# A change to a kernel

A Trainium2 kernel in raw Bass. Each change is traced through the code before it is run; then its result is given, and at the end why.

## The inputs

From the reference program:

~~~python
kernel_name = 'mk_xattn_ffn_d4_seqx_r4_7d67ff'
~~~

The reference program's inputs, by name, type and shape:

~~~text
x: float32 [8, 256, 256]
ctx_1024: float32 [8, 256, 256]
mask_BxS2_bk0: bool [8, 256]
L0_xattn_rms_scale: float32 [256]
L0_xattn_q_w: float32 [4, 256, 64]
L0_xattn_kv_w: float32 [2, 1, 256, 64]
L0_xattn_out_w: float32 [4, 64, 256]
L0_ffn_Wg: float32 [256, 8]
L0_ffn_W1: float32 [8, 256, 512]
L0_ffn_b1: float32 [8, 512]
L0_ffn_W2: float32 [8, 512, 256]
L0_ffn_b2: float32 [8, 256]
L1_xattn_Wq: float32 [256, 256]
L1_xattn_bq: float32 [256]
L1_xattn_Wk: float32 [256, 256]
L1_xattn_bk: float32 [256]
L1_xattn_Wv: float32 [256, 256]
L1_xattn_bv: float32 [256]
L1_xattn_Wo: float32 [256, 256]
L1_xattn_bo: float32 [256]
L1_ffn_gate_W: float32 [256, 8]
L1_ffn_gate_b: float32 [8]
L1_ffn_W1: float32 [8, 256, 512]
L1_ffn_b1: float32 [8, 512]
L1_ffn_W2: float32 [8, 512, 256]
L1_ffn_b2: float32 [8, 256]
L1_ffn_ln_gamma: float32 [256]
L1_ffn_ln_beta: float32 [256]
L2_xattn_ig_kernel: float32 [768, 4]
L2_xattn_ig_bias: float32 [4]
L2_xattn_fg_kernel: float32 [768, 4]
L2_xattn_fg_bias: float32 [4]
L2_xattn_outnorm_weight: float32 [4, 64]
L2_ffn_W_r: float32 [256, 256]
L2_ffn_W_k: float32 [256, 256]
L2_ffn_W_v: float32 [256, 256]
L2_ffn_mu_r: float32 [256]
L2_ffn_mu_k: float32 [256]
L3_xattn_Wq: float32 [256, 256]
L3_xattn_bq: float32 [256]
L3_xattn_Wk: float32 [256, 256]
L3_xattn_bk: float32 [256]
L3_xattn_Wv: float32 [256, 256]
L3_xattn_bv: float32 [256]
L3_xattn_Wo: float32 [256, 256]
L3_xattn_bo: float32 [256]
L3_ffn_router_w: float32 [8, 256]
L3_ffn_router_b: float32 [8]
L3_ffn_W: float32 [8, 256, 512]
L3_ffn_V: float32 [8, 256, 512]
L3_ffn_W_out: float32 [8, 512, 256]
~~~

## The kernel

This version passes the check below. Parts that the changes do not touch are left out, as marked.

~~~python
from contextlib import ExitStack
import numpy as np
import concourse.bass as bass
from concourse import mybir
F32 = mybir.dt.float32
BF16 = mybir.dt.bfloat16
I32 = mybir.dt.int32
U32 = mybir.dt.uint32
U8 = mybir.dt.uint8
ALU = mybir.AluOpType
ACT = mybir.ActivationFunctionType
AX = mybir.AxisListType
P = 128
B, S, D = 8, 256, 256
TPB = S // P
# ... lines 16 to 18 left out
E, H = 8, 512
HC = H // P
R = 128
TILES = 2 * B * S // R + E
CAPACITY = 512
CONST = {}
# ... lines 25 to 27 left out
    CONST[_name] = (_at, _at + _width)
    _at += _width
CONSTS = _at
PRIMED = 1
MINUS_ONES = float(np.array([0xBF80BF80], np.uint32).view(np.float32)[0])
def prime(eng, *sems):
    for sem in sems:
        eng.sem_inc(sem, PRIMED)
# ... lines 36 to 41 left out
    def sem(n):
        made.append(nc.alloc_semaphore(name + n))
        return made[-1]
    return sem
class Chain:
    def __init__(self, eng, sem, base=0):
        self.eng, self.sem, self.base, self.n = eng, sem, base, 0
    def __call__(self, ins):
        self.n += 1
        ins.then_inc(self.sem, 1)
        self.eng.wait_ge(self.sem, self.base + self.n)
def bcast(ap, n):
    return ap.unsqueeze(2).to_broadcast([ap.shape[0], ap.shape[1], n])
def layer_norm_stats(vector, X, stats, moments, var_eps, stats_done, ready, eps=LN_EPS):
# ... lines 56 to 84 left out
def after(eng, sem, count):
    if count > 0:
        eng.wait_ge(sem, count)
def mha_block(nc, G, layer, ctx_t, rt):
    HEADS, DH = 16, D // 16
# ... lines 90 to 93 left out
    X, PS, name = G.X, G.PS, layer + "_"
    w, vec, w_landed = G.weights["w_" + layer], G.weights["v_" + layer], G.landed[layer]
    with ExitStack() as ctx:
        sb = lambda n, shape, dt=F32: ctx.enter_context(nc.sbuf_tensor(name + n, shape, dt))
        sem = semaphores(nc, ctx, name)
# ... lines 99 to 128 left out
        block = ctx.enter_context(nc.Block())
# ... lines 130 to 132 left out
        def _(sync):
            for b in range(B):
                after(sync, v_done, b - 1)
                sync.dma_start(ctxT[:, b % 2, :, :], ctx_t[b].rearrange("(c p) n -> p c n", p=P)).then_inc(ctx_landed[b % 2], 16)
        @block.gpsimd
        def _(pool):
            layer_norm_root(pool, G, rstd, var_eps, var_ready, rstd_ready)
            pool.wait_ge(rstd_ready, 1)
            pool.wait_ge(w_landed, 16 * 2)
            for b in range(B + 3):
                if b < B:
                    after(pool, xT_done, b)
                    for i in range(TPB):
                        t = TPB * b + i
                        ins = pool.tensor_scalar(xn[:, i, :], X[:, t, :], moments[:, t, 0:1], rstd[:, t:t + 1],
                                                 ALU.subtract, ALU.mult)
                    ins.then_inc(xn_ready, 1)
                    pool.wait_ge(xn_ready, b + 1)
                    x = X[:, TPB * b:TPB * (b + 1), :]
                    pool.tensor_tensor(x, x, bo.unsqueeze(1).to_broadcast([P, TPB, D]), ALU.add).then_inc(bo_added, 1)
                if b >= 4:
                    rt.root(pool, b - 4)
                    rt.normalize(pool, b - 4)
                if b >= 5:
                    rt.scatter(pool, b - 5)
        @block.scalar
        def _(act):
# ... lines 160 to 221 left out
        def _(vector):
            if G.moments_made:
                vector.sem_inc(var_ready, 1)
# ... lines 225 to 240 left out
            def maximum(n):
                g = n // 4
                _, p, row = place(n % HEADS)
# ... lines 244 to 294 left out
        def _(pe):
# ... lines 296 to 325 left out
            def project_v(b):
                to = ps_q if b else ps_o
# ... lines 328 to 462 left out
REGION = CAP_TILES * R
SPARE = E * REGION
TOKENS = B * S
ROW = D + 8
TOK, TO, SHARE = D, D + 1, D + 2
LATER = 2 * ROW
class Dispatch:
    def __init__(self, nc, G, ctx, name, layer, joint, capacity=None):
        sb = lambda n, shape, dt=F32: ctx.enter_context(nc.sbuf_tensor(name + n, shape, dt))
        sem = semaphores(nc, ctx, name)
        self.G, self.joint, self.capacity = G, joint, capacity
# ... lines 474 to 482 left out
        self.expert = sb("expert", [P, NT, 2])
# ... lines 484 to 490 left out
        self.tiles, self.tiles_i = sb("tiles", [P, self.W, E]), sb("tiles_i", [P, self.W, E], I32)
        self.first = sb("first", [P, self.W, E])
        self.bounds = sb("bounds", [P, self.W, 3, E], I32)
# ... lines 494 to 501 left out
        self.padded = [[sem(f"padded{n}{e}_") for e in range(E)] for n in range(self.W)]
# ... lines 503 to 528 left out
    def normalize(self, eng, b):
        eng.wait_ge(self.rstd_ready, b + 1)
# ... lines 531 to 534 left out
    def turn(self, pe, b):
        to = self.turned_in[b % len(self.turned_in)]
# ... lines 537 to 551 left out
        at, n = {"rank": (0, TPB * self.W * E), "total": (64, self.W * E)}[part]
        return self.counts_in[:, at:at + n]
    def route(self, pe, b):
        to = self.small(b, "logits")
# ... lines 556 to 589 left out
    def count(self, pe, b):
        which = slice(2, 3) if self.joint else slice(0, 2)
        of = lambda t: self.chosen[:, b % 2, t, which, :].rearrange("p k e -> p (k e)")
        n = self.W * E
        rank, total = self.small(b, "rank"), self.small(b, "total")
        before, ones = self.G.const("before"), self.G.const("ones")
# ... lines 596 to 600 left out
        pe.matmul(total, ones, of(0), start=True, stop=False)
        pe.matmul(total, ones, of(1), start=False, stop=True).then_inc(self.counted, 1)
    def place(self, vector, b):
# ... lines 604 to 617 left out
        if self.joint:
            vector.tensor_copy(self.src[:, pair, TO:TO + 1], self.expert[:, pair, 0:1])
        else:
            second = self.slot[:, pair, 1:2]
            vector.tensor_scalar(self.src[:, pair, TO:TO + 1], second, 2.0, 1.0, ALU.mult, ALU.add)
# ... lines 623 to 628 left out
    def scatter(self, pool, b):
        pool.wait_ge(self.placed, b + 1)
        for t in (TPB * b, TPB * b + 1):
            for k in range(2):
                rows = self.G.rows[0 if self.joint or k == 0 else 1]
                pool.indirect_dma_start(rows[:, :], bass.IndirectOffsetOnAxis(self.slots[:, t, k:k + 1], 0),
# ... lines 635 to 638 left out
    def rows(self, n):
        rows = self.G.rows[n]
        return rows.rearrange("(n k) d -> n (k d)", k=2) if n else rows
    def bound(self, vector):
        chain = lambda ins: self.chain(vector, ins)
        region = self.G.const("region").unsqueeze(1).to_broadcast([P, self.W, E])
        tiles, first = self.tiles[:, :, :], self.first[:, :, :]
        vector.wait_ge(self.counts_read, B)
        vector.tensor_copy(self.bounds[:, :, 2, :], self.running[:, :, :]).then_inc(self.ends_ready, 1)
        chain(vector.tensor_tensor(tiles, self.running[:, :, :], region, ALU.subtract))
        if self.capacity:
            chain(vector.tensor_scalar(tiles, tiles, float(self.capacity), None, ALU.min))
        chain(vector.tensor_scalar(tiles, tiles, float(R - 1), 1.0 / R, ALU.add, ALU.mult))
        chain(vector.tensor_scalar(self.tiles_i[:, :, :], tiles, -0.498, None, ALU.add))
        chain(vector.tensor_scalar(tiles, self.tiles_i[:, :, :], 1.0, None, ALU.max))
        for k in range(self.W):
            ins = vector.tensor_tensor_scan(self.first[:, k, :], self.G.const("ones")[:, 0:E], self.tiles[:, k, :], 0.0,
                                            ALU.mult, ALU.add)
        chain(ins)
        vector.tensor_copy(self.bounds[:, :, 0, :], first)
        chain(vector.tensor_tensor(first, first, tiles, ALU.subtract))
        chain(vector.scalar_tensor_tensor(out=tiles, in0=region, scalar=1.0 / R, in1=first, op0=ALU.mult, op1=ALU.subtract))
        vector.tensor_copy(self.bounds[:, :, 1, :], tiles).then_inc(self.bounds_ready, 1)
# ... lines 662 to 677 stand in the diff
    WB = 3
    HALVES = ((0, 1), (2, 3))
    X, PS = G.X, G.PS
    with ExitStack() as ctx:
        sb = lambda m, shape, dt=F32: ctx.enter_context(nc.sbuf_tensor(name + m, shape, dt))
        sem = semaphores(nc, ctx, name)
        routed = rt.routed
        rt.in_banks([PS[0], PS[1]], [PS[2], PS[3]], PS[4])
        up = [[sb(f"up{q}{i}", [P, DC, H]) for i in range(UP)] for q in range(WB)]
        down = [sb(f"down{q}", [P, HC, D]) for q in range(WB)]
# ... lines 688 to 695 stand in the diff
        share, kept = sb("share", [P, 2, NT]), sb("kept", [P, NT, 2])
        took = sb("took", [P, NT, 2, D])
        gamma_beta = sb("gamma_beta", [P, 2, D])
# ... lines 699 to 702 left out
        shifted, weight_ready, share_s = sem("shifted"), sem("weight_ready"), sem("shares")
        took_landed = [sem(f"took{t}_landed") for t in range(NT)]
        added, stats_done = [sem("first_added"), sem("both_added")], sem("stats_done")
        z_ready, z_root, scaled, gained, out_stored = sem("z_ready"), sem("z_root"), sem("scaled"), sem("gained"), sem("out_stored")
        shifted_x = sem("shifted_x")
# ... lines 708 to 715 stand in the diff
        def each_expert(ends, body):
            for e in range(E):
                body(e, ends[e - 1] if e else 0, ends[e])
            return ends[-1]
# ... lines 720 to 725 stand in the diff
            pool.tensor_tensor(took[:, pair, 1, :], took[:, pair, 1, :],
                               gamma_beta[:, 0, :].unsqueeze(1).to_broadcast([P, TPB, D]), ALU.mult).then_inc(gained, 1)
# ... lines 728 to 777 left out
        @block.sync
        def _(sync):
            if biases is not None:
                sync.dma_start(b1[:, :, :].rearrange("p e c -> p (e c)"), biases[0]).then_inc(biases_landed, 16)
                sync.dma_start(b2[:, :, :].rearrange("p e d -> p (e d)"), biases[1]).then_inc(biases_landed, 16)
            if BOOST:
                sync.dma_start(gamma_beta[:, :, :].rearrange("p i d -> p (i d)"), affine).then_inc(affine_landed, 16)
            sync.wait_ge(rt.ends_ready, 1)
            rt.pad(sync, 0, pads[0], (0,))
            sync.wait_ge(rt.bounds_ready, 1)
            for p, at in enumerate(passes):
                prime(sync, at.x_landed)
# ... lines 790 to 797 stand in the diff
                    sync.wait_ge(rt.padded[p][e], 16)
                    rows = rows_of(sync, p, e) if e else first
                    with sync.Fori(lo, hi) as j:
                        sync.wait_ge(at.xT_ready, PRIMED + j)
                        sync.dma_start(xt[:, 0:width[p]], rows(j)).then_inc(at.x_landed, 16)
# ... lines 803 to 809 stand in the diff
                    continue
                sync.dma_start(took[:, t, :, :].rearrange("p k d -> p (k d)"),
                               G.yout[2 * P * t:2 * P * (t + 1), :].rearrange("(p k) d -> p (k d)", k=2)).then_inc(took_landed[t], 16)
# ... lines 813 to 818 left out
            sync.wait_ge(passes[-1].x_landed, PRIMED + 16 * count + 16)
            sync.sem_inc(went_on, 1)
# ... lines 821 to 827 stand in the diff
                rt.scatter(pool, B - 1)
            else:
# ... lines 830 to 832 left out
                    if step >= 3:
                        rt.scatter(pool, step - 3)
# ... lines 835 to 864 stand in the diff
                    pool.wait_ge(z_ready, b + 1)
                    pool.tensor_tensor(z_rstd[:, pair], z_var[:, pair], G.mhalf(TPB), ALU.pow).then_inc(z_root, 1)
# ... lines 867 to 869 left out
        @block.scalar
        def _(act):
# ... lines 872 to 878 left out
            for b in range(routed, B):
                rt.turned(act, b)
                if BOOST:
                    rt.weigh(act, b)
            act.wait_ge(rt.ends_ready, 1)
            rt.pad(act, 0, pads[0], range(1, 5))
            if not BOOST:
# ... lines 886 to 890 left out
            for p, at in enumerate(passes):
                prime(act, at.gate_ready)
                if not GLU:
                    prime(act, at.hT_ready[0])
                ends = ends_of(act, p)
                def expert(e, lo, hi):
                    n = E * p + e
                    if n + WB - 1 < E * len(passes):
                        if e:
                            act.wait_ge(at.y_done, PRIMED + lo)
                        elif p:
                            act.wait_ge(passes[0].y_done, PRIMED + count)
                        load(n + WB - 1)
                    with act.Fori(lo, hi) as j:
# ... lines 905 to 909 left out
                        else:
                            for m in HALVES[0]:
                                ins = act.activation(hT[:, m, :], ps_h[0][:, m * R:(m + 1) * R], ACT.Relu,
                                                     bias=b1[:, e, m:m + 1])
                            ins.then_inc(at.hT_ready[0], 1)
# ... lines 915 to 928 stand in the diff
                    if 1 <= step <= B:
                        rt.normalize(vector, step - 1)
                    if 2 <= step <= B + 1:
                        rt.choose(vector, step - 2)
                    if step >= 3:
                        rt.place(vector, step - 3)
# ... lines 935 to 941 stand in the diff
                                     ALU.subtract).then_inc(shifted, 1)
            if capacity:
                shares(vector.scalar_tensor_tensor(out=kept[:, :, :], in0=rt.expert[:, :, :], scalar=-float(REGION),
                                                   in1=rt.slot[:, :, :], op0=ALU.mult, op1=ALU.add))
                shares(vector.tensor_scalar(kept[:, :, :], kept[:, :, :], float(capacity), None, ALU.is_lt))
            def share_out():
                vector.wait_ge(weight_ready, 1)
                shares(vector.tensor_reduce(total[:, :], weight[:, :, :] if over_all else weight[:, :, 0:2], AX.X, ALU.add))
                shares(vector.reciprocal(total[:, :], total[:, :]))
                for k in range(2):
                    ins = vector.tensor_tensor(share[:, k, :], weight[:, :, k], total[:, :], ALU.mult)
                shares(ins)
                if capacity:
                    for k in range(2):
                        ins = vector.tensor_tensor(share[:, k, :], share[:, k, :], kept[:, :, k], ALU.mult)
                    shares(ins)
            if not GLU:
                vector.wait_ge(biases_landed, 32)
            for p, at in enumerate(passes):
                prime(vector, at.xT_ready, at.hT_ready[1], at.y_ready, at.gated, at.marked, at.based, at.summed)
                if GLU:
                    prime(vector, at.hT_ready[0])
                ends = ends_of(vector, p)
# ... lines 965 to 968 left out
                def marked(j):
                    vector.wait_ge(at.x_landed, PRIMED + 16 * j + 16)
                    vector.tensor_copy(marks[:, bass.ds(j, 1), :].rearrange("p o k -> p (o k)"), xt[:, TOK:TOK + 4]).then_inc(at.marked, 1)
                    if p:
                        based(j)
                def based(j):
                    if not isinstance(j, int):
                        vector.wait_ge(at.y_ready, PRIMED + j - 1)
                    vector.scalar_tensor_tensor(out=base[:, bass.ds(j % 2, 1), :].rearrange("p o d -> p (o d)"),
                                                in0=xt[:, ROW:ROW + D], scalar=xt[:, SHARE:SHARE + 1], in1=xt[:, 0:D],
                                                op0=ALU.mult, op1=ALU.add).then_inc(at.based, 1)
                marked(0)
                xT_of(0)
                if not BOOST:
                    share_out()
                def expert(e, lo, hi):
                    with vector.Fori(lo, hi) as j:
                        if GLU:
                            flat = lambda a: a[:, :, :].rearrange("p c r -> p (c r)")
                            vector.wait_ge(at.gate_ready, PRIMED + j + 1)
                            vector.wait_ge(at.y_done, PRIMED + j)
# ... lines 990 to 992 left out
                            for i, (m, _) in enumerate(HALVES):
                                part = flat(hT)[:, m * R:(m + 2) * R]
                                vector.tensor_tensor(part, ps_h[0][:, m * R:(m + 2) * R], part, ALU.mult).then_inc(at.hT_ready[i], 1)
                        else:
                            if p:
                                marked(j + 1)
                            vector.wait_ge(at.h_done, PRIMED + 2 * j + 2)
                            for m in HALVES[1]:
                                ins = vector.tensor_scalar(hT[:, m, :], ps_h[1][:, (m - 2) * R:(m - 1) * R],
                                                           b1[:, e, m:m + 1], 0.0, ALU.add, ALU.max)
                            ins.then_inc(at.hT_ready[1], 1)
# ... lines 1004 to 1030 stand in the diff
                combine(vector)
        @block.tensor
        def _(pe):
            pe.wait_ge(rt.w_landed, 32)
            if routed:
                rt.count(pe, B - 2)
                rt.turn(pe, B - 1)
                rt.route(pe, B - 1)
                rt.count(pe, B - 1)
            for step in () if routed else range(1, B + 4):
# ... lines 1041 to 1044 left out
                if 3 <= step <= B + 2:
                    rt.count(pe, step - 3)
            pe.wait_ge(rt.bounds_ready, 1)
            for p, at in enumerate(passes):
                prime(pe, at.xT_done, at.h_done, at.y_done)
                ends = ends_of(pe, p)
                def transposes(j):
                    pe.wait_ge(at.x_landed, PRIMED + 16 * j + 16)
                    pe.wait_ge(at.xT_ready, PRIMED + j)
                    for c in range(DC):
                        to = ps_t[:, c * R:(c + 1) * R]
                        if p:
                            pe.matmul(to, xt[:, c * P:(c + 1) * P], G.const("ident"), start=True, stop=False)
                            ins = pe.matmul(to, xt[:, ROW + c * P:ROW + (c + 1) * P], half[:, :], start=False, stop=True)
                        else:
                            ins = pe.transpose(to, xt[:, c * P:(c + 1) * P], G.const("ident"))
                    ins.then_inc(at.xT_done, 1)
                transposes(0)
                def expert(e, lo, hi):
# ... lines 1064 to 1066 left out
                    with pe.Fori(lo, hi) as j:
                        pe.wait_ge(at.xT_ready, PRIMED + j + 1)
                        for i in reversed(range(UP)):
                            for m in range(HC):
                                into = ps_h[i][:, m * R:(m + 1) * R] if GLU else ps_h[m // 2][:, m % 2 * R:(m % 2 + 1) * R]
# ... lines 1072 to 1077 left out
                        pe.wait_ge(at.y_ready, PRIMED + j)
# ... lines 1079 to 1082 left out
                        ins.then_inc(at.y_done, 1)
# ... lines 1084 to 1086 left out
        rt = Dispatch(nc, G, ctx, "r0_", "route0", True)
# ... lines 1088 to 1091 left out
    rt.routed = B - 1
def l1(nc, G, a):
    with ExitStack() as ctx:
        rt = Dispatch(nc, G, ctx, "r1_", "route1", False)
# ... lines 1096 to 1099 left out
        rt = Dispatch(nc, G, ctx, "r3_", "route3", True, CAPACITY)
# ... lines 1101 to 1105 left out
def l0_attention(nc, G, a):
    HEADS, DH = 4, 64
# ... lines 1108 to 1111 left out
    X, PS, name = G.X, G.PS, "a0_"
    with ExitStack() as ctx:
        sb = lambda n, shape, dt=F32: ctx.enter_context(nc.sbuf_tensor(name + n, shape, dt))
        sem = semaphores(nc, ctx, name)
# ... lines 1116 to 1146 left out
        block = ctx.enter_context(nc.Block())
        @block.gpsimd
        def _(pool):
            step = Chain(pool, root_s)
            half = G.mhalf(NT)
            pool.wait_ge(var_ready, 1)
            step(pool.tensor_tensor(rstd[:, :], var_eps[:, :], half, ALU.pow))
            step(pool.tensor_tensor(xf[:, :], rstd[:, :], rstd[:, :], ALU.mult))
            step(pool.tensor_tensor(xf[:, :], xf[:, :], moments[:, :, 1], ALU.mult))
            step(pool.tensor_scalar(xf[:, :], xf[:, :], RMS_EPS, None, ALU.add))
            step(pool.tensor_tensor(xf[:, :], xf[:, :], half, ALU.pow))
            pool.tensor_tensor(xf[:, :], xf[:, :], rstd[:, :], ALU.mult).then_inc(root_ready, 1)
            pool.wait_ge(c_sq_ready, 1)
            pool.tensor_tensor(cf[:, :], c_sq[:, :], half, ALU.pow).then_inc(root_ready, 1)
        @block.scalar
        def _(act):
            prime(act, xnT_ready, v_ready, prob_ready)
            def x_turned(b, q):
                act.wait_ge(xT_done, PRIMED + b + 1)
                act.wait_ge(v_done, PRIMED + b)
                act.copy(xnT[:, :, :].rearrange("p c s -> p (c s)"), ps_x[:, :])
                act.copy(cnT[:, :, :].rearrange("p c s -> p (c s)"), ps_q[:, :]).then_inc(xnT_ready, 1)
            def values(b, q):
                act.wait_ge(v_done, PRIMED + b + 1)
                if not isinstance(b, int) or b >= 2:
                    act.wait_ge(pv_done, PRIMED + GB * (b - 1))
                act.copy(vaug[:, q, :, 0:DH], ps_q[:, 0:TPB * DH].rearrange("p (k v) -> p k v", v=DH)).then_inc(v_ready, 1)
            def exponents(b, q, g, before):
                if isinstance(b, int) and b == B:
                    return
                act.wait_ge(max_ready, PRIMED + GB * b + g + 1)
                if before is not None or g >= 2:
                    act.wait_ge(probT_done, PRIMED + GB * b + g - 1)
                for i in range(2):
                    ins = act.activation(prob[:, g % 2, i, :], masked[:, g % 2, i, :], ACT.Exp,
                                         bias=nmax[:, g % 2, i:i + 1], scale=-1.0)
                ins.then_inc(prob_ready, 1)
            act.wait_ge(G.mask_landed, 16)
            act.copy(kept[:, :, :], G.mask[:, :, :]).then_inc(kept_ready, 1)
            act.wait_ge(ones_ready, 1)
            over_batches(act, {1: x_turned, 3: values}, exponents, GB, {})
        @block.vector
        def _(vector):
# ... lines 1190 to 1254 left out
            def pair(b, q, g, before):
                if not isinstance(b, int) or b < B:
# ... lines 1257 to 1260 left out
                    vector.tensor_tensor(m, ps_s[:, :].rearrange("p (h s) -> p h s", s=S),
                                         floor[:, bass.ds(b, 1), :].to_broadcast([P, 2, S]), ALU.max).then_inc(masked_ready, 1)
# ... lines 1263 to 1281 left out
        def _(pe):
# ... lines 1283 to 1377 left out
def l2_attention(nc, G, a):
    HEADS, DH = 4, 64
# ... lines 1380 to 1383 left out
    X, PS, name = G.X, G.PS, "a2_"
    BIG = 3.0e38
    with ExitStack() as ctx:
        sb = lambda n, shape, dt=F32: ctx.enter_context(nc.sbuf_tensor(name + n, shape, dt))
        sem = semaphores(nc, ctx, name)
# ... lines 1389 to 1419 left out
        block = ctx.enter_context(nc.Block())
        @block.sync
        def _(sync):
            sync.dma_start(ctxT[:, :, :, :].rearrange("p b c s -> p (b c) s"),
                           a["ctxT"].rearrange("b (c p) s -> p (b c) s", p=P)).then_inc(ctx_landed, 16)
        @block.gpsimd
        def _(pool):
# ... lines 1427 to 1468 left out
        def _(act):
            prime(act, decay_ready, square_ready)
            act.wait_ge(abs_ready, 1)
            act.activation(soft[:, :, :], soft[:, :, :], ACT.Exp, scale=-1.0).then_inc(act_s, 1)
            act.wait_ge(act_s, 1)
            act.activation(soft[:, :, :], soft[:, :, :], ACT.Ln, bias=1.0).then_inc(soft_ready, 1)
            act.wait_ge(cols_done, 1)
            rows_of = lambda i: ps_c[:, i * NT * HEADS:(i + 1) * NT * HEADS]
            act.activation(cols[:, 1, :, :].rearrange("p t n -> p (t n)"), rows_of(1), ACT.Exp, scale=-1.0)
            act.mul(cols[:, 0, :, :].rearrange("p t n -> p (t n)"), rows_of(0), -1.0).then_inc(cols_ready, 1)
            def exponents(b, q, n, before):
                if isinstance(b, int) and b == B:
                    return
                act.wait_ge(expo_ready, PRIMED + HEADS * b + n + 1)
                if before is not None or n >= 2:
                    act.wait_ge(cT_ready, PRIMED + HEADS * b + n - 1)
                act.activation(decay[:, n % 2, :], expo[:, n % 2, :], ACT.Exp).then_inc(decay_ready, 1)
            def squares(b, q):
                act.wait_ge(h_ready, PRIMED + b + 1)
                act.activation(square[:, :, :], h[:, :, :], ACT.Square).then_inc(square_ready, 1)
            over_batches(act, {}, exponents, HEADS, {1: squares})
        @block.vector
        def _(vector):
# ... lines 1492 to 1502 left out
            def x_turned(b):
                vector.wait_ge(xT_done, PRIMED + b + 1)
                vector.tensor_copy(xnT[:, bass.ds(b, 1), :, :].rearrange("p o c s -> p (o c s)"), ps_x[:, :]).then_inc(xnT_ready, 1)
# ... lines 1506 to 1581 left out
            def variance(b, q):
# ... lines 1583 to 1586 left out
                vector.sem_inc(chain_s, 1)
# ... lines 1588 to 1592 left out
        def _(pe):
# ... lines 1594 to 1675 left out
def l2_ffn(nc, G, a):
    X, PS, name = G.X, G.PS, "f2_"
    with ExitStack() as ctx:
        sb = lambda n, shape, dt=F32: ctx.enter_context(nc.sbuf_tensor(name + n, shape, dt))
        sem = semaphores(nc, ctx, name)
# ... lines 1681 to 1696 left out
        block = ctx.enter_context(nc.Block())
        @block.sync
        def _(sync):
            for i in range(3):
                sync.dma_start(w[:, i, :, :], a["w_mix"][i].rearrange("(c p) n -> p c n", p=P)).then_inc(landed, 16)
            sync.dma_start(mu[:, :, :].rearrange("p i c -> p (i c)"), a["mu_mix"]).then_inc(landed, 16)
        @block.gpsimd
        def _(pool):
            layer_norm_root(pool, G, rstd, var_eps, var_ready, rstd_ready)
        @block.scalar
        def _(act):
            prime(act, xnT_ready, relu_s, act_ready, recep_ready)
            act.wait_ge(zero_ready, 1)
            def x_turned(b, q):
                act.wait_ge(xT_done, PRIMED + b + 1)
                act.wait_ge(mixed_ready, PRIMED + 2 * b)
                act.copy(xnT[:, q, :, 1:S + 1], PS[q][:, :].rearrange("p (c s) -> p c s", s=S)).then_inc(xnT_ready, 1)
            def body(b, q, more):
                act.wait_ge(k_done, PRIMED + b + 1)
                act.wait_ge(v_done, PRIMED + b)
                k = act_k[:, q, :, :].rearrange("p c s -> p (c s)")
                act.activation(k, PS[2 + q][:, :], ACT.Relu).then_inc(relu_s, 1)
                act.wait_ge(relu_s, PRIMED + b + 1)
                act.activation(k, k, ACT.Square).then_inc(act_ready, 1)
                if more:
                    x_turned(b + 1, 1 - q)
                act.wait_ge(r_done, PRIMED + b + 1)
                act.activation(recep[:, q, :, :].rearrange("p k d -> p (k d)"), PS[4 + q][:, :],
                               ACT.Sigmoid).then_inc(recep_ready, 1)
            x_turned(0, 0)
            one_ahead(act, body)
        @block.vector
        def _(vector):
            prime(vector, step_s, out_s, added, xn_ready, mixed_ready)
            vector.memset(xnT[:, :, :, 0:1], 0.0).then_inc(zero_ready, 1)
            layer_norm_stats(vector, X, stats, moments, var_eps, stats_done, var_ready)
            vector.wait_ge(landed, 16 * 4)
            vector.wait_ge(rstd_ready, 1)
            def mix(b, q):
                vector.wait_ge(xT_done, PRIMED + b)
                for k in range(TPB):
                    ins = vector.tensor_scalar(xn[:, q, k, :], X[:, TPB * b + k, :], moments[:, TPB * b + k, 0:1],
                                               rstd[:, bass.ds(TPB * b + k, 1)], ALU.subtract, ALU.mult)
                ins.then_inc(xn_ready, 1)
                vector.wait_ge(xnT_ready, PRIMED + b + 1)
                before, now = xnT[:, q, :, 0:S], xnT[:, q, :, 1:S + 1]
                vector.tensor_tensor(step_x[:, :, :], now, before, ALU.subtract).then_inc(step_s, 1)
                vector.wait_ge(step_s, PRIMED + b + 1)
                if not isinstance(b, int) or b >= 2:
                    vector.wait_ge(r_done, PRIMED + b - 1)
                for i in (1, 0):
                    for c in range(DC):
                        ins = vector.scalar_tensor_tensor(out=mixed[:, q, i, c, :], in0=step_x[:, c, :],
                                                          scalar=mu[:, i, c:c + 1], in1=before[:, c, :],
                                                          op0=ALU.mult, op1=ALU.add)
                    ins.then_inc(mixed_ready, 1)
            def body(b, q, more):
                if more:
                    mix(b + 1, 1 - q)
                vector.wait_ge(recep_ready, PRIMED + b + 1)
                vector.wait_ge(v_done, PRIMED + b + 1)
                vector.wait_ge(added, PRIMED + b)
                vector.tensor_tensor(out[:, :, :], PS[6 + q][:, :].rearrange("p (k d) -> p k d", d=D),
                                     recep[:, q, :, :], ALU.mult).then_inc(out_s, 1)
                vector.wait_ge(out_s, PRIMED + b + 1)
                x = X[:, bass.ds(TPB * b, TPB), :]
                vector.tensor_tensor(x, x, out[:, :, :], ALU.add).then_inc(added, 1)
            mix(0, 0)
            one_ahead(vector, body)
        @block.tensor
        def _(pe):
# ... lines 1768 to 1805 left out
class Shared:
    def __init__(self, X, consts, PS):
        self.X, self.consts, self.PS = X, consts, PS
    def const(self, name):
        lo, hi = CONST[name]
        return self.consts[:, lo:hi]
# ... lines 1812 to 1820 left out
def build(nc, a, out):
    x_rows = a["x"].rearrange("b (k p) d -> p (b k) d", p=P)
    out_rows = out.rearrange("b (k p) d -> p (b k) d", p=P)
    with ExitStack() as ctx:
        X = ctx.enter_context(nc.sbuf_tensor("X", [P, NT, D], F32))
        consts = ctx.enter_context(nc.sbuf_tensor("consts", [P, CONSTS], F32))
        PS = [ctx.enter_context(nc.psum_tensor(f"bank{i}", [P, 512], F32)) for i in range(8)]
        x_landed = ctx.enter_context(nc.semaphore("x_landed"))
        stored = ctx.enter_context(nc.semaphore("stored"))
        G = Shared(X, consts, PS)
        G.moments_made = False
        G.stats = ctx.enter_context(nc.sbuf_tensor("x_stats", [P, NT, 6], F32))
        G.moments = ctx.enter_context(nc.sbuf_tensor("x_moments", [P, NT, 2], F32))
        G.var_eps = ctx.enter_context(nc.sbuf_tensor("x_var_eps", [P, NT], F32))
        G.mask = ctx.enter_context(nc.sbuf_tensor("mask", [P, B, S], U8))
        G.mask_landed = ctx.enter_context(nc.semaphore("mask_landed"))
        G.context = ctx.enter_context(nc.sbuf_tensor("context", [P, NT, D], F32))
        G.context_landed = ctx.enter_context(nc.semaphore("context_landed"))
        G.weights, G.landed = {}, {}
        for layer, parts in KEPT.items():
            G.landed[layer] = ctx.enter_context(nc.semaphore(f"weights_{layer}_landed"))
# ... lines 1842 to 1862 stand in the diff
                    if len(shape) == 3:
                        to, source = to[:, :, :, :].rearrange("p i c n -> p (i c) n"), source.rearrange("i (c p) n -> p (i c) n", p=P)
                    elif len(shape) == 2:
                        to, source = to[:, :, :], source.rearrange("(c p) n -> p c n", p=P)
                    else:
                        to = to[:, :]
                    eng.dma_start(to, source).then_inc(G.landed[layer], 16)
            @block.scalar
            def _(act):
                act.dma_start(G.context[:, :, :], a["ctx"].rearrange("b (k p) d -> p (b k) d", p=P)).then_inc(G.context_landed, 16)
                act.dma_start(G.mask[:, :, :].rearrange("p b s -> p (b s)"), a["kept"].to_broadcast([P, B * S])).then_inc(G.mask_landed, 16)
            @block.sync
            def _(sync):
                sync.dma_start(X[:, :, :], x_rows).then_inc(x_landed, 16)
                sync.dma_start(consts[:, :], a["consts"]).then_inc(x_landed, 16)
                for layer in KEPT:
                    keep(sync, layer)
                sync.wait_ge(x_landed, 32)
        for layer in LAYERS:
            layer(nc, G, a)
        with nc.Block() as block:
            @block.sync
            def _(sync):
                if not G.out_written:
                    sync.dma_start(out_rows, X[:, :, :]).then_inc(stored, 16)
                    sync.wait_ge(stored, 16)
                sync.wait_ge(G.context_landed, 16)
                sync.wait_ge(G.mask_landed, 16)
                for layer, parts in KEPT.items():
                    sync.wait_ge(G.landed[layer], 16 * len(parts))
# ... lines 1893 to 1900 left out
def constants():
    c = np.zeros((P, CONSTS), np.float32)
    def put(name, value):
        lo, hi = CONST[name]
# ... lines 1905 to 1928 left out
    for q, at in (("q", S), ("k", 0)):
# ... lines 1930 to 1934 left out
def kernel(**inputs):
# ... lines 1936 to 1939 left out
    rows = lambda a: np.broadcast_to(a.reshape(1, -1), (P, a.size))
# ... lines 1941 to 1988 left out
~~~

## The check

Each version is built for the chip and then run in the instruction-level simulator with its race detector on. The run must end, and the outputs must be finite and agree with the reference within bounds. A version can fail by a data race, a semaphore race, a deadlock, NaN or inf, wrong values, a read of memory that it has not written, or a refusal by the build. The simulator fills memory that was never written with NaN and refuses most reads of bytes that still belong to an earlier tile. The race detector takes semaphore waits and drains, with what follows from them, as order. Queue order serves between TensorE's matmuls and transposes, except in the row-tile case below; on another engine it does not order a compute instruction's write after an earlier compute instruction's read, whatever the distance. It also counts as data races, when nothing orders them, two engines on one PSUM bank and 32-partition quadrant, reads included; two matmuls from different row tiles of one tiling mode into one bank and quadrant; and two Pool instructions in which different Q7 cores both read or both write the same 16 partitions, the cores being counted from each operand's start partition. A wait on an engine's compute instruction covers its earlier compute instructions. Most reads of SBUF or PSUM bytes last written under another tensor's name are refused, padding included.

## Change 1, to the kernel above

~~~diff
--- before.py
+++ after.py
@@ -662,16 +662,16 @@
     def pad(self, eng, n, pads, experts):
         for e in experts:
             at = eng.value_load(self.bounds[0:1, n, 2, e:e + 1], min_val=0, max_val=SPARE - R)
-            eng.dma_start(self.rows(n)[bass.ds(at, R), :], pads[:, :]).then_inc(self.padded[n][e], 16)
+            eng.dma_start(self.rows(n)[bass.ds(at, R), :], pads[e % 2][:, :]).then_inc(self.padded[n][e], 16)
 class Pass:
     def __init__(self, sem, p):
         s = lambda n: sem(f"{n}{p}_")
         self.x_landed, self.xT_done, self.xT_ready = s("x_landed"), s("xT_done"), s("xT_ready")
         self.h_done, self.hT_ready = s("h_done"), [s("hT0_ready"), s("hT1_ready")]
         self.gate_ready, self.gated = s("gate_ready"), s("gated")
-        self.y_done, self.y_ready, self.stored = s("y_done"), s("y_ready"), s("stored")
+        self.y_done, self.y_ready, self.stored = s("y_done"), s("y_ready"), [s("stored0"), s("stored1")]
         self.based, self.summed = s("based"), s("summed")
-        self.marked, self.taken = s("marked"), s("taken")
+        self.marked = s("marked")
 def moe_block(nc, G, name, rt, weights, biases, capacity=None, over_all=True, affine=None, out_rows=None):
     GLU, BOOST = biases is None, affine is not None
     UP = len(weights) - 1
@@ -688,8 +688,7 @@
         b1, b2 = sb("b1", [P, E, HC]), sb("b2", [P, E, D])
         xt, xT = sb("xt", [P, LATER if BOOST else ROW]), sb("xT", [P, DC, R])
         hT, gate = sb("hT", [P, HC, R]), sb("gate", [P, HC, R])
-        y, z, sent = sb("y", [P, ROW]), sb("z", [P, D]), sb("sent", [P, ROW])
-        sent_to = sb("sent_to", [P, 1], U32)
+        y, z, y2 = sb("y", [P, 2, ROW]), sb("z", [P, 2, D]), sb("y2", [P, D])
         half, base = sb("half", [P, P]), sb("base", [P, 2, D])
         marks, to = sb("marks", [P, TILES + 1, 4]), sb("to", [P, 2], U32)
         weight, total = sb("weight", [P, NT, 8]), sb("total", [P, NT])
@@ -708,8 +707,9 @@
         went_on = sem("went_on")
         ps_t, ps_y, ps_h = PS[4], PS[5], [PS[6], PS[7]]
         passes = [Pass(sem, p) for p in range(2 if BOOST else 1)]
-        pads = [G.pads[1], G.pads[0]] if BOOST else [G.pads[0][:, 0:ROW]]
         width = [ROW, LATER]
+        pads = [[sb(f"pad{p}{k}", [P, width[p]]) for k in range(2)] for p in range(len(passes))]
+        zeroed = sem("zeroed")
         block = ctx.enter_context(nc.Block())
         def ends_of(eng, p):
             return [eng.value_load(rt.bounds[0:1, p, 0, e:e + 1], min_val=0, max_val=TILES) for e in range(E)]
@@ -720,6 +720,11 @@
         def rows_of(eng, p, e):
             start = eng.value_load(rt.bounds[0:1, p, 1, e:e + 1], min_val=0, max_val=E * CAP_TILES)
             return lambda j: rt.rows(p)[bass.ds(((j + start).with_bounds(min_val=0, max_val=E * CAP_TILES - 1)) * R, R), :]
+        def all_stored(eng, at, count):
+            pairs = (count + 1) >> 1
+            for k in range(2):
+                eng.wait_ge(at.stored[k], 16 * (k + 1) + 16 * pairs)
+                eng.sem_inc(went_on, 1)
         def gain(pool, b):
             pair = slice(TPB * b, TPB * (b + 1))
             pool.wait_ge(scaled, b + 1)
@@ -790,8 +795,7 @@
                 first = rows_of(sync, p, 0)
                 ends = ends_of(sync, p)
                 if p:
-                    sync.wait_ge(passes[0].stored, 16 + 16 * count)
-                    sync.sem_inc(went_on, 1)
+                    all_stored(sync, passes[0], count)
                 else:
                     sync.wait_ge(rt.scattered, rt.all_scattered)
                 def tiles(e, lo, hi):
@@ -803,7 +807,7 @@
                 count = each_expert(ends, tiles)
                 sync.wait_ge(at.xT_ready, PRIMED + count)
                 sync.dma_start(xt[:, 0:width[p]], rt.rows(p)[0:R, :]).then_inc(at.x_landed, 16)
-                sync.wait_ge(at.stored, 16 + 16 * count)
+                all_stored(sync, at, count)
             for t in range(NT):
                 if BOOST:
                     sync.dma_start(took[:, t, 0, :], G.yout[P * t:P * (t + 1), :]).then_inc(took_landed[t], 16)
@@ -821,7 +825,9 @@
         @block.gpsimd
         def _(pool):
             for p, at in enumerate(passes):
-                pool.dma_start(G.yout[2 * TOKENS + p * R:2 * TOKENS + (p + 1) * R, :], pads[0][:, 0:D]).then_inc(at.stored, 16)
+                for i, k in enumerate((0, 1, 1)):
+                    at_row = 2 * TOKENS + (3 + 3 * p + i) * R
+                    pool.dma_start(G.yout[at_row:at_row + R, :], X[:, 0, :]).then_inc(at.stored[k], 16)
             if routed:
                 rt.root(pool, B - 1)
                 rt.scatter(pool, B - 2)
@@ -835,30 +841,26 @@
             pool.wait_ge(rt.ends_ready, 1)
             rt.pad(pool, 0, pads[0], range(5, E))
             pool.wait_ge(rt.bounds_ready, 1)
+            if BOOST:
+                rt.pad(pool, 1, pads[1], range(E))
             for p, at in enumerate(passes):
-                prime(pool, at.taken)
+                away, width = (G.rows[1], ROW) if BOOST and p == 0 else (G.yout, D)
+                count = pool.value_load(rt.bounds[0:1, p, 0, E - 1:E], min_val=1, max_val=TILES)
                 if p:
                     pool.wait_ge(affine_landed, 16)
-                def tiles(e, lo, hi):
-                    if BOOST and p == 0:
-                        rt.pad(pool, 1, pads[1], (e,))
-                    if p:
-                        x = X[:, TPB * e:TPB * (e + 1), :]
+                    for b in range(B):
+                        x = X[:, TPB * b:TPB * (b + 1), :]
                         pool.tensor_tensor(x, x, gamma_beta[:, 1, :].unsqueeze(1).to_broadcast([P, TPB, D]),
                                            ALU.add).then_inc(shifted_x, 1)
-                    away, width = (G.rows[1], ROW) if BOOST and p == 0 else (G.yout, D)
-                    with pool.Fori(lo, hi) as j:
-                        pool.wait_ge(at.stored, 16 + 16 * j)
+                with pool.Fori(0, (count + 1) >> 1) as j:
+                    for k in range(2):
+                        pool.wait_ge(at.y_ready, PRIMED + 2 * j + k + 1)
                         pool.sem_inc(went_on, 1)
-                        pool.wait_ge(at.y_ready, PRIMED + j + 1)
-                        pool.sem_inc(went_on, 1)
-                        pool.tensor_copy(sent_to[:, 0:1], to[:, 0:1])
-                        pool.tensor_copy(sent[:, 0:width], (z if p else y)[:, 0:width]).then_inc(at.taken, 1)
-                        pool.wait_ge(at.taken, PRIMED + j + 1)
-                        pool.sem_inc(went_on, 1)
-                        pool.indirect_dma_start(away[:, :], bass.IndirectOffsetOnAxis(sent_to[:, 0:1], 0),
-                                                sent[:, 0:width], None).then_inc(at.stored, 16)
-                each_expert(ends_of(pool, p), tiles)
+                        if k:
+                            pool.wait_ge(at.stored[1], 32 + 16 * j)
+                            pool.sem_inc(went_on, 1)
+                        pool.indirect_dma_start(away[:, :], bass.IndirectOffsetOnAxis(to[:, k:k + 1], 0),
+                                                (z if p else y)[:, k, 0:width], None).then_inc(at.stored[k], 16)
             if BOOST:
                 for b in range(B):
                     pair = slice(TPB * b, TPB * (b + 1))
@@ -915,14 +917,31 @@
                 count = each_expert(ends, expert)
         @block.vector
         def _(vector):
+            def lay_pads():
+                lo, _ = CONST["pads"]
+                trash, none, beside = (G.consts[:, lo + k:lo + k + 1] for k in range(3))
+                tiles = [pad for of in pads for pad in of]
+                for pad in tiles:
+                    ins = vector.memset(pad[:, :], 0.0)
+                ins.then_inc(zeroed, 1)
+                vector.wait_ge(zeroed, 1)
+                for p in range(len(passes)):
+                    for k in range(2):
+                        vector.tensor_scalar(pads[p][k][:, TOK:TOK + 1], trash, float(R * k), None, ALU.add)
+                        if BOOST and p == 0:
+                            vector.tensor_scalar(pads[p][k][:, TO:TO + 1], beside, float(2 * R * k), None, ALU.add)
+                        else:
+                            vector.tensor_copy(pads[p][k][:, TO:TO + 1], none)
             if routed:
                 rt.moments_of(vector, B - 1)
                 rt.place(vector, B - 2)
                 rt.normalize(vector, B - 1)
+                lay_pads()
                 rt.choose(vector, B - 1)
                 rt.place(vector, B - 1)
             else:
                 rt.begin(vector)
+                lay_pads()
                 for step in range(B + 3):
                     if step < B:
                         rt.moments_of(vector, step)
@@ -935,7 +954,7 @@
             rt.bound(vector)
             shares = Chain(vector, share_s)
             if BOOST:
-                shares(vector.memset(y[:, D:ROW], 0.0))
+                shares(vector.memset(y[:, :, D:ROW], 0.0))
                 shares(vector.tensor_scalar(half[:, :], G.const("ident"), 0.5, None, ALU.mult))
             if not BOOST:
                 vector.tensor_tensor(weight[:, :, :], rt.best[:, :, :], rt.best[:, :, 0:1].to_broadcast([P, NT, 8]),
@@ -1004,27 +1023,31 @@
                         if not p:
                             marked(j + 1)
                         xT_of(j + 1)
+                        out_to = lambda a: a[:, bass.ds(j % 2, 1), 0:D].rearrange("p o d -> p (o d)")
                         mark = lambda k: marks[:, bass.ds(j, 1), k]
                         vector.wait_ge(at.marked, PRIMED + j + 1)
-                        vector.wait_ge(at.taken, PRIMED + j)
+                        vector.wait_ge(at.stored[0], 16 + 16 * (j >> 1))
+                        vector.wait_ge(at.stored[1], 16 + 16 * ((j + 1) >> 1))
                         if not BOOST:
-                            vector.scalar_tensor_tensor(out=to[:, 0:1], in0=mark(1), scalar=float(e), in1=mark(0),
+                            vector.scalar_tensor_tensor(out=to[:, bass.ds(j % 2, 1)], in0=mark(1), scalar=float(e), in1=mark(0),
                                                         op0=ALU.not_equal, op1=ALU.add)
                         else:
-                            vector.tensor_copy(to[:, 0:1], mark(0 if p else 1))
+                            vector.tensor_copy(to[:, bass.ds(j % 2, 1)], mark(0 if p else 1))
                         vector.wait_ge(at.y_done, PRIMED + j + 1)
                         if GLU:
-                            vector.tensor_copy(y[:, 0:D], ps_y[:, 0:D]).then_inc(at.y_ready, 1)
+                            vector.tensor_copy(out_to(y), ps_y[:, 0:D]).then_inc(at.y_ready, 1)
                         elif p:
-                            vector.tensor_tensor(y[:, 0:D], ps_y[:, 0:D], b2[:, e, :], ALU.add).then_inc(at.summed, 1)
+                            vector.tensor_tensor(y2[:, :], ps_y[:, 0:D], b2[:, e, :], ALU.add).then_inc(at.summed, 1)
                             vector.wait_ge(at.summed, PRIMED + j + 1)
                             vector.wait_ge(at.based, PRIMED + j + 1)
-                            vector.scalar_tensor_tensor(out=z[:, :], in0=y[:, 0:D], scalar=mark(3),
+                            vector.scalar_tensor_tensor(out=out_to(z), in0=y2[:, :], scalar=mark(3),
                                                         in1=base[:, bass.ds(j % 2, 1), :].rearrange("p o d -> p (o d)"),
                                                         op0=ALU.mult, op1=ALU.add).then_inc(at.y_ready, 1)
                         else:
-                            vector.tensor_tensor(y[:, 0:D], ps_y[:, 0:D], b2[:, e, :], ALU.add).then_inc(at.y_ready, 1)
-                each_expert(ends, expert)
+                            vector.tensor_tensor(out_to(y), ps_y[:, 0:D], b2[:, e, :], ALU.add).then_inc(at.y_ready, 1)
+                count = each_expert(ends, expert)
+                vector.wait_ge(at.y_ready, PRIMED + count)
+                vector.sem_inc(at.y_ready, 1)
             if BOOST:
                 fuse(vector)
             else:
@@ -1842,21 +1865,9 @@
             for n, shape in parts:
                 G.weights[n] = ctx.enter_context(nc.sbuf_tensor("kept_" + n, [P] + shape, F32))
         G.out_rows, G.out_written = out_rows, False
-        G.rows = [nc.dram_tensor(f"rows{i}", ((i + 1) * (SPARE + R), ROW), F32, kind="Internal").ap() for i in range(2)]
-        G.yout = nc.dram_tensor("yout", (2 * TOKENS + 2 * R, D), F32, kind="Internal").ap()
-        G.pads = [ctx.enter_context(nc.sbuf_tensor(f"pad{i}", [P, (LATER, ROW)[i]], F32)) for i in range(2)]
-        zeroed = ctx.enter_context(nc.semaphore("zeroed"))
+        G.rows = [nc.dram_tensor(f"rows{i}", ((i + 1) * (SPARE + 2 * R), ROW), F32, kind="Internal").ap() for i in range(2)]
+        G.yout = nc.dram_tensor("yout", (2 * TOKENS + 9 * R, D), F32, kind="Internal").ap()
         with nc.Block() as block:
-            @block.vector
-            def _(vector):
-                vector.memset(G.pads[0][:, :], 0.0)
-                vector.memset(G.pads[1][:, :], 0.0).then_inc(zeroed, 1)
-                vector.wait_ge(zeroed, 1)
-                vector.wait_ge(x_landed, 32)
-                lo, _ = CONST["pads"]
-                vector.tensor_copy(G.pads[0][:, TOK:TOK + 2], consts[:, lo:lo + 2])
-                vector.tensor_copy(G.pads[1][:, TOK:TOK + 1], consts[:, lo:lo + 1])
-                vector.tensor_copy(G.pads[1][:, TO:TO + 1], consts[:, lo + 2:lo + 3])
             def keep(eng, layer):
                 for n, shape in KEPT[layer]:
                     to, source = G.weights[n], a[n]
~~~

### Trace

**Step 1: the hunks in order.**
- `Dispatch.pad` reads `pads[e % 2]`, increments `padded[n][e]`.
- `Pass`: `stored` becomes two semaphores and `taken` goes.
- Buffers: `y` is [P,2,ROW], `z` is [P,2,D], `y2` is new, `sent` and `sent_to` go.
- `pads[p][k]` and `zeroed` become per layer.
- `all_stored` is new; sync uses it before pass 1 and after each pass.
- Pool start: three DMAs per pass from `X[:, 0, :]` to `yout`, on `stored[0]`, `stored[1]`, `stored[1]`.
- Pool body: all pass-1 pads early, the X additions before the loop, a loop over pairs.
- Vector: `lay_pads`, two-slot `to`, `y`, `z`, new `stored` waits, a final `y_ready` increment.
- `build`: larger `rows` and `yout`, global pads removed.

**Step 2: pads.** Are they written before they are read? `lay_pads` memsets four or two tiles, waits `zeroed`, then fills TOK and TO. The readers follow `rt.ends_ready`, which vector increments later in `bound`; a wait on that instruction covers the earlier writes. The operands are SBUF fp32 with an AP column and a float, legal on Vector. The removed block's `x_landed` wait is still made by sync at the end of the first Block, before any layer.

**Step 3: trash rows.** For the non-BOOST case, `to` = (mark1 != e) + mark0. The constant's values are in left-out lines; if trash is 2·TOKENS + row, parity 0 gives offsets up to 128 and parity 1 gives 129 to 256. The initial DMAs begin at offset 3·128 = 384, and the last block (p=1, i=2) is block 8 of 9. The `rows[1]` growth to 2·(SPARE + 256) holds offset 2·127 + 1 + 256 = 511. Neighbouring tiles of different experts have different parity, since each expert has at least one tile (the `max` with 1.0). These ranges are disjoint.

**Step 4: store counts.** After the initial DMAs, `stored[0]` is 16 and `stored[1]` is 32. Vector's waits at tile t:
- t=0: `stored[0]` >= 16, `stored[1]` >= 16.
- t=1: 16 and 32.
- t=2: 32 (store 0 done) and 32.
- t=3: 32 and 48 (store 1 done).
- t=2m: 16+16m, and 16+16m, which tile 2m-1 already demanded.

Slot t%2 is therefore free before each write. The counts do not starve anything.

**Step 5: an odd last tile.** Take count=9. Pool runs 5 pairs. The last k=1 waits `y_ready` >= PRIMED+10, supplied by `vector.sem_inc(at.y_ready, 1)` after the wait for PRIMED+9. It also waits `stored[1]` >= 32+64 = 96, which is 32 plus the four odd stores. It then repeats tile 7's store with unchanged slot 1 contents, to the same rows. `all_stored` asks 16+80 and 32+80, both reached. With count=8, four pairs run and the extra increment is unused. No deadlock, and the values agree.

**Step 6: slots between passes.** Can pass 1 write `to[:, 0]` while a pass-0 store reads it? Sync makes `all_stored(passes[0])` before the first pass-1 row load, and vector's pass-1 writes follow `at.x_landed`. That closes it.

**Step 7: are increments on `stored` ordered with its waits?** For `stored[0]`, one initial DMA is issued, and each k=0 store is issued after a `y_ready` whose producer waited on the previous store. For `stored[1]`, each k=1 store follows `pool.wait_ge(at.stored[1], 32 + 16 * j)`. The initial pair is different:
`for i, k in enumerate((0, 1, 1))` ... `.then_inc(at.stored[k], 16)`
issues i=1 and i=2 back to back, both on `stored[1]`, with no wait between. At t=0 vector makes `vector.wait_ge(at.stored[1], 16 + 16 * ((j + 1) >> 1))` = 16, out of an eventual 32. Unless an earlier wait orders the pair, either DMA, or a mixture of the engines' single increments, can meet it. The Trainium skill's DMA page says that two DMAs in flight sharing one semaphore allow a wait for the first count to pass on the second's increments, and that the same queue does not order completions. Does an earlier wait order the pair? Pool's first `stored[1]` wait needs `y_ready` PRIMED+2, which comes after tile 0. Sync waits on `stored` only at a pass end. No wait on `stored` itself orders the two increments before the wait at 16. The old code had a single initial DMA and a wait at 16, so this pair is new. Every MoE layer meets it, starting with the first, non-BOOST one.

**Step 8: the source of the initial DMAs.** `X[:, 0, :]` is read by both passes' initial DMAs. In the BOOST layer, pool at p=1 writes `X[:, 0:2, :]` with the `gamma_beta` addition. Pass 0's DMAs are covered: pool waited `passes[0].stored[1]` >= 32, and vector's `stored[0]` wait precedes `y_ready`. Pass 1's three are not: before the addition pool waits only `affine_landed` and pass-0 semaphores, and `passes[1].stored` is first waited by vector at pass 1's tile 0. That leaves a read by DMA and a write by Pool with no order: a data race in a later layer. The old source was a pad tile that nothing rewrote.

**Step 9: other places.** The pass-1 pads, now issued before pass 0, write past the end of each region's filled rows, and sync still waits `padded[p][e]`. The pool function makes `width` local for its whole body; a use in its left-out lines cannot be judged. `>> 1` on a loaded value depends on the builder, also unseen. SBUF grows by a few KiB; the total cannot be formed.

**Step 10: weighing.** Two likely faults stand. The wait at 16 on `stored[1]`, with two DMA increments of 16 issued back to back, occurs on every schedule, in the first MoE layer. The X race in the BOOST layer comes later. The numbers themselves would come out right, so the race detector should be what stops the run. The forecast is a semaphore race; the remaining doubt is whether the detector takes DMAs of one queue as ordered.

Verdict before the run: it fails with a semaphore race (chance of passing: 24 in 100).

### Result

The version passed the check. It also gave the right result on a Trainium2 chip.

## Why change 1 passed

A near version failed with a data race:

~~~text
RaceCondition: Single-core race (core 0)
WRITE(yout) without proper synchronization with prior op WRITE(yout) that updates f0_stored00_ to 16, but this WRITE only waited on f0_stored00_ >= 0. Both are SDMA packets (numbered per (queue, engine) ring, over the whole run, in the order their producers registered them): prior is packets on SWDGE queue 0 (qPoolDynamic) engines 0,1,2,3,4,5,6,7,8,9,10,11,12,13,14,15 (#0 on engine 0); current is packets on SWDGE queue 0 (qPoolDynamic) engines 0,1,2,3,4,5,6,7,8,9,10,11,12,13,14,15 (#1 on engine 0): same ring (engine 0), but no packet from #0 up to (not including) #1 carries DMB or WB, and a bi [cut]
[cut]
~~~

From that version to this one (the hunks that bear on the fault; 5 others are left out):

~~~diff
--- before.py
+++ after.py
@@ -825,6 +826,7 @@
         def _(pool):
             for p, at in enumerate(passes):
-                for k in (0, 1, 1):
-                    pool.dma_start(G.yout[2 * TOKENS + p * R:2 * TOKENS + (p + 1) * R, :], pads[0][:, 0:D]).then_inc(at.stored[k], 16)
+                for i, k in enumerate((0, 1, 1)):
+                    at_row = 2 * TOKENS + (3 + 3 * p + i) * R
+                    pool.dma_start(G.yout[at_row:at_row + R, :], X[:, 0, :]).then_inc(at.stored[k], 16)
             if routed:
                 rt.root(pool, B - 1)
@@ -1843,19 +1866,7 @@
                 G.weights[n] = ctx.enter_context(nc.sbuf_tensor("kept_" + n, [P] + shape, F32))
         G.out_rows, G.out_written = out_rows, False
-        G.rows = [nc.dram_tensor(f"rows{i}", ((i + 1) * (SPARE + R), ROW), F32, kind="Internal").ap() for i in range(2)]
-        G.yout = nc.dram_tensor("yout", (2 * TOKENS + 2 * R, D), F32, kind="Internal").ap()
-        G.pads = [ctx.enter_context(nc.sbuf_tensor(f"pad{i}", [P, (LATER, ROW)[i]], F32)) for i in range(2)]
-        zeroed = ctx.enter_context(nc.semaphore("zeroed"))
+        G.rows = [nc.dram_tensor(f"rows{i}", ((i + 1) * (SPARE + 2 * R), ROW), F32, kind="Internal").ap() for i in range(2)]
+        G.yout = nc.dram_tensor("yout", (2 * TOKENS + 9 * R, D), F32, kind="Internal").ap()
         with nc.Block() as block:
-            @block.vector
-            def _(vector):
-                vector.memset(G.pads[0][:, :], 0.0)
-                vector.memset(G.pads[1][:, :], 0.0).then_inc(zeroed, 1)
-                vector.wait_ge(zeroed, 1)
-                vector.wait_ge(x_landed, 32)
-                lo, _ = CONST["pads"]
-                vector.tensor_copy(G.pads[0][:, TOK:TOK + 2], consts[:, lo:lo + 2])
-                vector.tensor_copy(G.pads[1][:, TOK:TOK + 1], consts[:, lo:lo + 1])
-                vector.tensor_copy(G.pads[1][:, TO:TO + 1], consts[:, lo + 2:lo + 3])
             def keep(eng, layer):
                 for n, shape in KEPT[layer]:
~~~

The easiest place to break is overlapping DMA writes to `yout`. In the near version the three opening DMAs of a pass all wrote `G.yout[2 * TOKENS + p * R:...]` with no wait between them. The message names f0_stored00_ at 16 as the prior, packets #0 and #1 on one ring, so the pair is likely the k=0 DMA and the first k=1 DMA. The deciding rule, in the message and on the DMA page, is that one ring does not order two writes.

Now `at_row = 2 * TOKENS + (3 + 3 * p + i) * R` gives blocks 3 to 8, and `yout` has 9 R spare rows.

Trash rows stay apart too. Tile t's store can overlap only its neighbour's, and neighbours of different experts use pads of different parity. The repeated odd store is held by `pool.wait_ge(at.stored[1], 32 + 16 * j)`. What the near version's other differences would have raised is not run.

`X[:, 0, :]` is safe: pass 1's opening DMAs come before Pool's last scatters on the same ring. The page says a later completion implies earlier reads are finished. Sync waits on `rt.scattered`, then loads rows, which lead to `y_ready`, which Pool awaits before writing X.

The wait for 16 on `stored[1]` at tile 0 guards no slot; tile 1 asks for 32.

The trace in hindsight. Step 7 went wrong as a forecast. It took `vector.wait_ge(at.stored[1], 16 + 16 * ((j + 1) >> 1))` at tile 0 as a failure because two DMAs can supply the 16. The DMA page does allow mixed increments, but Pool issues its last scatters after both DMAs on the same queue, and sync waits for `rt.scattered` in full before the row load that vector awaits, so both increments have landed by then; slot 1 is first written at tile 1, which waits for 32, the full count of both. The checker accepted it; which rule lets it do so is not printed.

Step 8 is false. It claimed no order between the reads of `X[:, 0, :]` and Pool's addition, looking only at waits on `passes[1].stored`. `sync.wait_ge(rt.scattered, rt.all_scattered)` covers DMAs issued later on the same queue, and the page guarantees that earlier reads are then finished.

Step 1 listed the opening DMAs, but no step singled out their disjoint rows as the riskiest write; step 3 did count the blocks correctly. The counts in steps 4 and 5 hold.

To carry over. When opening DMAs that only prime a semaphore are multiplied, check that their destinations are disjoint. For a source overwritten later, look for a waited DMA issued after them on the same ring and engines, since its completion covers their reads.
